# A change to a kernel

A Trainium2 kernel in raw Bass. Each change is traced through the code before it is run; then its result is given, and at the end why.

## The kernel

This version passes the check below. Parts that the changes do not touch are left out, as marked.

~~~python
from contextlib import ExitStack
import concourse.bass as bass
from concourse import mybir
ALU = mybir.AluOpType
ACT = mybir.ActivationFunctionType
AX_X = mybir.AxisListType.X
F32 = mybir.dt.float32
F32R = mybir.dt.float32r
P = 128
EPS = 1e-5
MASKED = -1e30
LOWEST = -3e38
GH = 4
HALF = 512
QUART = 256
# ... lines 16 to 19 left out
ERING = 8
SRING = 2
XB = 512
# ... lines 23 to 30 stand in the diff
Q, K = 0, 1
HIGH = (1, 0)
LOW = (0, 1)
QK_RING = 4
V_RING = 4
TURN_AT, TURN_AFTER = (23, 29, 33, 35), (7, 9, 10, 11)
TURN_AFTER_ALONE = (7, 8, 9, 10)
SPLIT_AT, SPLIT_LAST_AT = {37: 0, 38: 1, 39: 2}, 0
# ... lines 39 to 45 stand in the diff
O_COPY_AT = {10: (0, 0), 16: (0, 1), 0: (1, 2), 2: (1, 3)}
# ... lines 47 to 49 left out
RA = 256
# ... lines 51 to 60 left out
W2_SHIFT, W2_EARLY, W2_EARLY_AT = 4, 2, 36
PIECE_BODY = 13
# ... lines 63 to 72 left out
MAXES = (
# ... lines 74 to 83 left out
NMX = len(MAXES)
# ... lines 85 to 93 left out
assert sorted((qt, part) for chunks, _ in MAXES for qt, part, _, _ in chunks) == \
# ... lines 95 to 100 left out
    return None
# ... lines 102 to 111 stand in the diff
    eng.wait_ge(sem, value)
def build(nc, x, cond, Wqkv, Wproj, bproj, W1, b1, W2, b2, g1, be1, g2, be2, Wada, bada, out):
    B, T, D = x.shape
    H, HD = 16, 32
    F = W1.shape[1]
    KT = D // P
    FT = F // P
    ROWS = B * T
    QK3 = 3 * D
    SCALE = float(HD) ** -0.5
    IPB = H // GH
# ... lines 123 to 131 left out
    qk_dram = nc.dram_tensor("qk_split", (2, IPB, P, 2, ROWS), F32, kind="Internal").ap()
    v_dram = nc.dram_tensor("values", (ROWS, D), F32, kind="Internal").ap()
    o_dram = nc.dram_tensor("attended", (D, ROWS), F32, kind="Internal").ap()
    s_dram = nc.dram_tensor("sums", (H, ROWS), F32, kind="Internal").ap()
    mod_dram = nc.dram_tensor("modulation", (6, B, D), F32, kind="Internal").ap()
    with ExitStack() as keep:
        sems = {}
        def sem(name):
            if name not in sems:
                sems[name] = keep.enter_context(nc.semaphore(name))
            return sems[name]
        def sb(stack, name, shape, dt=F32):
            return stack.enter_context(nc.sbuf_tensor(name, shape, dt))
        def sb_full_low(stack, name, shape):
            with nc.sbuf_tensor(name + "_full", shape, F32) as full:
# ... lines 147 to 150 left out
        ident = sb(keep, "ident", [P, P])
        coef = sb(keep, "coef", [P, 4, B, KT])
        b1c = sb(keep, "b1c", [P, FT])
        gb = sb(keep, "gb", [P, 4, KT])
        power = sb(keep, "power", [P, NXR])
        att = ExitStack()
        wqkv_h = sb(att, "wqkv_h", [P, KT, QK3], F32R)
        wqkv, wqkv_l = sb_full_low(att, "wqkv", [P, KT, QK3])
        xin = sb(att, "xin", [P, NXR, D])
        xm_h = sb(att, "xm_h", [P, KT, XB], F32R)
        xm_l = sb(att, "xm_l", [P, KT, XB], F32R)
        qk_hl = sb(att, "qk_hl", [P, QK_RING, 2, XB])
        vout = sb(att, "vout", [P, V_RING, D])
        with nc.sbuf_tensor("wada", [P, 6, KT, D], F32) as wada:
            pass
        e = sb(att, "e", [P, ERING, GH, QUART])
        qst = sb(att, "qst", [P, 2, GH, HALF], F32R)
# ... lines 168 to 176 stand in the diff
        kst = sb(att, "kst", [P, GH, T + QUART], F32R)
        o_sb = sb(att, "o_sb", [P, 2, HALF])
        mask_q = sb(att, "mask_q", [P, 1, 1, P])
        sT = sb(att, "sT", [P, KT, B])
# ... lines 181 to 188 left out
        psS = psum(att, "psS", [P, GH, HALF])
        psT = psum(att, "psT", [P, 2, HALF])
        psA = psum(att, "psA", [P, 2, HALF])
# ... lines 192 to 234 left out
        qk_stored = [sem(f"qk_stored{s}") for s in range(QK_RING)]
        v_stored = [sem(f"v_stored{s}") for s in range(V_RING)]
        o_stored = [sem(f"o_stored{s}") for s in range(2)]
        A_NLO = A_NQK
# ... lines 239 to 241 left out
        wq_v = Wqkv.rearrange("(k p) n -> p k n", p=P)
        wa_v = Wada.rearrange("(k p) n -> p k n", p=P)
        W2_PIECES = FT // 2
        def w2_at(m):
# ... lines 246 to 251 stand in the diff
            i = u * 2 + ahead
            return i // IPB, i % IPB
        def score_bank(s, hp, with_a):
# ... lines 255 to 260 left out
        def ended(u, s, with_a, after_a):
            if s >= 0:
                return (u + AHEAD, item_ended(s)) if with_a and item_ended(s) is not None else None
            return (u - 1 + AHEAD, item_ended(s + BODY_STEPS)) if after_a and item_ended(s + BODY_STEPS) is not None \
                else None
        def item_bank(n, alone):
            return n % 2 if alone and n <= TURN_AFTER_ALONE[0] else 1
        def turn_bank(ia, k, alone):
            return 1 if not alone else 0 if ia > 0 else k % 2
        def key_cols(kt, par):
            c = P * kt + (T if kt < 2 and par else 0)
            return slice(c, c + P)
# ... lines 273 to 284 stand in the diff
                        wait(sp, sem("xn_ready"), ia)
                    else:
                        sp.wait_ge(sem("xm_lo"), ia * KT)
                    past(sp, "sp")
# ... lines 289 to 310 stand in the diff
                sp.wait_ge(sem("o_copied"), i * 4 + n + 1)
                past(sp, "sp")
                cols = bass.ds(b * T + QUART * (3 - n), QUART)
                sp.dma_start(o_dram[bass.ds(hg * P, P), cols], o_sb[:, n % 2, 0:QUART]).then_inc(o_stored[n % 2], 16)
                sp.dma_start(s_dram[bass.ds(hg * GH, GH), cols], o_sb[0:P:HD, n % 2, QUART:2 * QUART])\
                  .then_inc(o_stored[n % 2], 16)
            def load_rows(u, ahead, p, kind, tile, cols, done):
                b, hg = group(u, ahead)
# ... lines 319 to 331 left out
            def load_q(u, ahead, p):
                wait(sp, sem("scores_ready"), u * (2 * BODY_STEPS) + (ahead - 1) * (2 * NCH) + 4 * (LAST_SLOT[p] + 1))
                past(sp, "sp")
                c = QUART * (p % 2)
# ... lines 336 to 343 stand in the diff
                for tile, kind in ((kmx, K), (qmx, Q)):
                    src = qk_dram[kind, hg, :, HIGH[kind]] if isinstance(u, int) else \
                        qk_dram[kind, bass.ds(hg, 1), :, HIGH[kind]].rearrange("a p r -> (a p) r")
                    sp.dma_start(tile[:, ahead % 2, :].bitcast(F32), src[:, bass.ds(b * T, T)])\
                      .then_inc(max_loaded[ahead % 2], 16)
            def load_v(u, ahead):
                b, hg = group(u, ahead)
                for s in range(V_RING):
                    sp.wait_ge(v_stored[s], (b + 1) * (2 * A_NV // V_RING * 16))
                    past(sp, "sp")
                wait(sp, sem("pv_done"), u * BODY_SLOTS + (ahead - 1) * SLOTS)
# ... lines 355 to 383 stand in the diff
                wait(sp, sem("att_ready"), u)
# ... lines 385 to 395 left out
            def load_x_gate(u):
                wait(sp, sem("x1_based"), u)
                load_gate(gate1[:], 2, u, sem("gate1_loaded"))
                for dst, src in ((bias1[:, 0], bproj), (bias2[:, 0], b2)):
                    sp.dma_start(dst, src.partition_broadcast(P)).then_inc(sem("gate1_loaded"), 16)
                wait(sp, sem("turned2"), 2 * u)
                sp.dma_start(xc[:], x_rows[bass.ds(u * RA, RA)].rearrange("(r p) d -> p r d", p=P))\
                  .then_inc(sem("xc_loaded"), 16)
# ... lines 404 to 427 left out
                sp.wait_ge(sem("mod_stored"), 32)
                load_x_gate(0)
                load_gate2(0, 0)
            def w2_load(n):
                sp.dma_start(w2_piece(w2_full, n), w2_v[:, 2 * n:2 * n + 2, :]).then_inc(sem(f"w2_loaded{n}"), 16)
# ... lines 433 to 442 left out
            def body(u, with_a, with_ln, after_a, pieces):
                last = isinstance(u, int) and u == NU - 1
                for s in range(BODY_STEPS):
# ... lines 446 to 460 left out
                    if r in O_STORE_AT:
                        back, n = O_STORE_AT[r]
# ... lines 463 to 469 stand in the diff
                    if s in (1, 2, 3, 4) and s - 1 < pieces:
# ... lines 471 to 484 left out
            body(NU - 2, False, False, False, 4)
# ... lines 486 to 497 stand in the diff
                for par in range(2):
# ... lines 499 to 503 left out
                sp.wait_ge(sem(f"out_stored{par}"), 16 * (NA // 2))
# ... lines 505 to 531 stand in the diff
                    pe.wait_ge(sem("xn_ready"), ia + 1)
                if not alone:
                    pe.wait_ge(sem("a_copied"), (ia - 1) * A_ITEMS + TURN_AFTER[k])
                elif ia > 0 and k == 0:
                    pe.wait_ge(sem("a_copied"), (ia - 1) * A_ITEMS + TURN_AFTER_ALONE[0])
# ... lines 537 to 543 left out
            def a_item(ia, n, first, end, alone, turns):
                bank = item_bank(n, alone)
                if first == 0:
# ... lines 547 to 551 left out
                        pe.wait_ge(sem("a_copied"), ia * A_ITEMS)
                    elif alone and n <= TURN_AFTER_ALONE[0]:
                        pe.wait_ge(sem("a_copied"), ia * A_ITEMS + n - 1)
                    elif turns and n in TURN_AFTER:
                        pe.wait_ge(sem("a_modulated"), (ia + 1) * A_TURNS + TURN_AFTER.index(n) + 1)
                    else:
                        pe.wait_ge(sem("a_copied"), ia * A_ITEMS + n)
                for q in range(first, end):
                    k = q // 3
# ... lines 561 to 573 stand in the diff
                    mm.then_inc(sem("a_formed"), 1)
            def max_item(u, ahead, n):
                i = u * 2 + ahead
                if n == 0:
                    pe.wait_ge(max_loaded[ahead % 2], (u + ahead // 2 + 1) * 32)
                    wait(pe, sem("m_turned"), i)
                wait(pe, sem("max_reduced"), i * NMX + n)
                for qt, part, k0, w, col in placed(MAXES[n][0]):
                    for h in range(GH):
                        rows = slice(HD * h, HD * (h + 1))
                        mm = pe.matmul(psS[:, h, col:col + w], qmx[rows, ahead % 2, qt * P:(qt + 1) * P],
                                       kmx[rows, ahead % 2, k0:k0 + w], start=True, stop=True,
                                       skip_group_check=True)
                mm.then_inc(sem("max_formed"), 1)
            def max_turn(u, ahead):
                pe.wait_ge(sem("max_joined"), u * 2 + ahead + 1)
                pe.transpose(psS[0:GH * KTN, 0, 0:P], mxc[:].rearrange("p s h t -> p (s h t)"), ident[:])\
                  .then_inc(sem("max_turned"), 1)
# ... lines 592 to 669 left out
            def body(u, with_a, with_ln):
                last = isinstance(u, int) and u == NU - 1
                for s in range(BODY_STEPS):
# ... lines 673 to 680 left out
                    at = item_at(s) if with_a else None
                    late = s % 2 == 1 and at is not None and at[1] == 0
                    if at and not late and not ahead:
# ... lines 684 to 691 stand in the diff
# ... lines 692 to 703 left out
# ... lines 704 to 724 stand in the diff
# ... lines 725 to 776 left out
            for m in range(FT - OUT_LAG, FT):
# ... lines 778 to 788 stand in the diff
                ca, cb = (coef[:, w, b, k:k + 1] if isinstance(ia, int) else
                          coef[:, w, bass.ds(b, 1), k] for w in (0, 1))
# ... lines 791 to 803 stand in the diff
                c = s % NCH
                w = CHUNKS[c][3]
                if s % 2 == 0:
                    wait(act, sem("pv_done"), u * BODY_SLOTS + s // 2 - 2)
# ... lines 808 to 811 left out
            def o_copy(u, it, n):
                i = u * 2 + it
                wait(act, o_stored[n % 2], i * 64 + n // 2 * 32)
                act.wait_ge(sem("pv_done"), i * SLOTS + LAST_SLOT[3 - n] + 1)
                act.activation(o_sb[:, n % 2, :], psO, ACT.Copy).then_inc(sem("o_copied"), 1)
            def piece_high(u, q):
                n = (u - PIECE_BODY) * 4 + q
                act.wait_ge(sem(f"w1p_loaded{q}"), (u - PIECE_BODY + 1) * 16)
# ... lines 820 to 828 stand in the diff
                act.wait_ge(sem("m_turned"), u * 2 + ahead + 1)
                past(act, "act")
                act.dma_start(qst[96:97, half].rearrange("a j q -> a (j q)").bitcast(F32),
                              m_row[16 * half:16 * half + 16, :].bitcast(F32)).then_inc(m_loaded[half], 16)
# ... lines 833 to 851 left out
            def body(u, with_a, with_ln, after_a, pieces):
                last = isinstance(u, int) and u == NU - 1
                for s in range(BODY_STEPS):
                    h, r = divmod(s, NCH)
                    exps(u, s, with_a)
                    if r in O_COPY_AT:
# ... lines 858 to 865 stand in the diff
                        a_copy(u + AHEAD, item_ended(s), False)
# ... lines 867 to 870 left out
# ... lines 871 to 890 stand in the diff
# ... lines 891 to 917 left out
# ... lines 918 to 951 stand in the diff
            def ln_aggregate(ia):
                for r in range(NXR):
                    dve.wait_ge(sem("ln_stats"), ia * NXR + r + 1)
                    past(dve, "dve")
                    dve.bn_aggr(aggr[:, r], stats[:, r]).then_inc(sem("ln_aggr"), 1)
                dve.wait_ge(sem("ln_aggr"), ia * NXR + NXR)
                dve.tensor_scalar_add(veps[:], aggr[:, :, 1], EPS).then_inc(sem("ln_veps"), 1)
# ... lines 959 to 966 left out
            def layer_norm(ia):
# ... lines 968 to 973 stand in the diff
                dve.wait_ge(sem("a_modulated"), ia * A_TURNS + k + 1)
                if not (isinstance(ia, int) and ia == 0):
# ... lines 976 to 978 left out
                    else:
                        dve.wait_ge(sem("a_formed"), ia * A_ITEMS)
                high, low = (t[:, k].rearrange("p (r c) -> p r c", c=P) for t in (xm_h, xm_l))
                dve.tensor_copy(high, modulated(ia, k)).then_inc(sem("xm_hi"), 1)
# ... lines 983 to 993 stand in the diff
                chunks, diag = MAXES[n]
                if n == 0:
                    wait(dve, sem("max_joined"), i)
                dve.wait_ge(sem("max_formed"), i * NMX + n + 1)
                if diag is not None:
                    at = psS[:].rearrange("p h (j c) -> p h j c", c=P)[:, :, diag]
                    dve.tensor_tensor(at, at, mask_q[:].to_broadcast([P, GH, len(chunks), P]), ALU.add)\
                       .then_inc(sem("max_masked"), 1)
                    dve.wait_ge(sem("max_masked"), i * len(MASKED_PIECES) + MASKED_PIECES.index(n) + 1)
                for qt, part, _, w, col in placed(chunks):
                    reduce = dve.tensor_reduce(mx[:, part, :, qt], psS[:, :, col:col + w], AX_X, ALU.max)
                reduce.then_inc(sem("max_reduced"), 1)
            def max_join(u, ahead):
                i = u * 2 + ahead
                dve.wait_ge(sem("max_reduced"), i * NMX + NMX)
                first, second = (mx[:, part].rearrange("p h (s t) -> p s h t", s=2) for part in range(2))
                dve.tensor_tensor(mxc[:], first, second, ALU.max).then_inc(sem("max_joined"), 1)
            def max_row(u, ahead):
                i = u * 2 + ahead
                for s in range(2):
                    wait(dve, m_loaded[s], i * 16)
                dve.wait_ge(sem("max_turned"), i + 1)
                dve.tensor_copy(m_row[:], psS[0:GH * KTN, 0, 0:P]).then_inc(sem("m_turned"), 1)
            def body(u, with_a, with_ln, after_a):
                last = isinstance(u, int) and u == NU - 1
                for s in range(BODY_STEPS):
# ... lines 1020 to 1022 left out
                    if r == MAX_TURN_AT and not (last and h == 1):
                        max_row(u, h + 1)
                    if with_a and s == SPLIT_LAST_AT and not (isinstance(u, int) and u == 0):
# ... lines 1026 to 1033 stand in the diff
                    if item:
                        a_high(*item)
                    if with_ln and s in LN_STATS_AT:
                        ln_stats(u + AHEAD + 1, LN_STATS_AT.index(s))
                    if with_ln and s == LN_AGGR_AT:
                        ln_aggregate(u + AHEAD + 1)
# ... lines 1040 to 1080 stand in the diff
            body(NU - AHEAD - 1, True, False, True)
# ... lines 1082 to 1204 left out
        def _(pool):
            pool.memset(ident[:], 0.0).then_inc(sem("pool_set"), 1)
# ... lines 1207 to 1209 left out
            pool.affine_select(out=ident[:], in_=ident[:], compare_op=ALU.not_equal, fill=1.0, base=0,
                               pattern=[[-1, P]], channel_multiplier=1).then_inc(sem("ident_ready"), 1)
# ... lines 1212 to 1228 stand in the diff
                    pool.wait_ge(sem("exp_done"), (u * BODY_STEPS + s) * 2 + 2)
                    past(pool, "pool")
                    at = e[:, s % ERING, :, 0:P]
                    pool.affine_select(out=at, in_=at, compare_op=ALU.is_ge, fill=0.0, base=0,
                                       pattern=[[0, GH], [1, P]], channel_multiplier=-1).then_inc(sem("masked"), 1)
            def add(u, t):
                h, i = divmod(t, SLOTS)
                first, second, to = e[:, 2 * t % ERING], e[:, (2 * t + 1) % ERING], es[:, i % SRING]
# ... lines 1237 to 1257 left out
            def body(u, with_a, with_ln, after_a, pieces):
                for s in range(BODY_STEPS):
# ... lines 1260 to 1269 left out
                    for part in range(2):
                        q = PIECE_AT.get(s - PIECE_LOW_LAG - 2 * part)
# ... lines 1272 to 1283 stand in the diff
            past(pool, "pool")
# ... lines 1285 to 1334 left out
~~~

## The check

Each version is built for the chip and then run in the instruction-level simulator with its race detector on. The run must end, and the outputs must be finite and agree with the reference within bounds. A version can fail by a data race, a semaphore race, a deadlock, NaN or inf, wrong values, a read of memory that it has not written, or a refusal by the build. The simulator fills memory that was never written with NaN and refuses most reads of bytes that still belong to an earlier tile.

## Change 1, to the kernel above

~~~diff
--- before.py
+++ after.py
@@ -23,8 +23,8 @@
 NXR = XB // P
 AHEAD = 3
 A_TURNS = 4
-A_NV, A_NQK = 4, 8
-A_ITEMS = A_NV + A_NQK
+A_NQK, A_NV = 8, 4
+A_ITEMS = A_NQK + A_NV
 A_MM = 12
 A_SHARES = ((6, 0, 6), (2, 8, 2), (6, 0, 6), (1, 5, 1, 5), (2, 8, 2), (5, 1, 5, 1)) * 2
 A_STORE_LAG = 2
@@ -39,7 +39,10 @@
 LOAD_X_AT = (2, 3, 4, 5)
 LN_STATS_AT, LN_AGGR_AT, LN_NORM_AT = (8, 10, 12, 14), 15, (17, 18, 20, 21)
 MAX_AT = {1: (1, 3), 3: (1, 4), 5: (1, 5), 7: (1, 6), 9: (1, 7), 11: (1, 8)} | {15: (2, 0), 17: (2, 1), 19: (2, 2)}
-MAX_FIRST_AT = dict(enumerate([(1, n) for n in range(6)])) | {7: (1, 6), 9: (1, 7), 11: (1, 8)}
+MAX_ALONE_AT = {(1, 5): (0, 0), (1, 6): (0, 1), (1, 7): (0, 2), (1, 8): (0, 3), (1, 9): (0, 4), (1, 10): (0, 5),
+                (2, 0): (0, 6), (2, 1): (0, 7), (2, 3): (0, 8), (2, 6): (1, 0), (2, 8): (1, 1), (2, 10): (1, 2)}
+TURN_ALONE_AT, PLACE_ALONE_AT = (2, 5), (2, 7)
+MOD_FORM_AT, MOD_TURN_AT = 7, 9
 JOIN_AT, MAX_TURN_AT = 12, 13
 PLACE_AT = {15: (1, 1), 1: (0, 0)}
 LOAD_MAX_AT, LOAD_V_AT = 9, 12
@@ -102,10 +105,8 @@
 def item_ended(s):
     at = item_at(s) if s >= 0 else None
     return at[0] if at and at[2] == A_MM and at[1] < A_MM else None
-def max_at(u, h):
-    if isinstance(u, int) and u == 0 and h == 0:
-        return MAX_FIRST_AT | {r: piece for r, piece in MAX_AT.items() if piece[0] == 2}
-    return MAX_AT
+def mod_place(n, half):
+    return (32 * (2 * n + half), 0, 0) if n < 2 else (32 * (n - 2), 1, 256 * half)
 def wait(eng, sem, value):
     if isinstance(value, int) and value <= 0:
         return
@@ -168,9 +169,10 @@
         es = sb(att, "es", [P, SRING, GH, QUART])
         xn_first = es[:].rearrange("p s h q -> p (s h q)").rearrange("p (r d) -> p r d", r=NXR)
         with ExitStack() as setup:
-            bada_sb = sb(setup, "bada_sb", [B, 6, D])
-            mod = sb(setup, "mod", [B, 6, D])
-            csb = sb(setup, "csb", [B, 4, D])
+            bada_sb = sb(setup, "bada_sb", [P, 2, D])
+            mod = sb(setup, "mod", [P, 2, D])
+            csb = sb(setup, "csb", [B, D])
+            silu = sb(setup, "silu", [P, 3, KT * B])
         vst = sb(att, "vst", [P, 2, KTN, GH * HD])
         qmx = sb(att, "qmx", [P, 2, T], F32R)
         kmx = sb(att, "kmx", [P, 2, T], F32R)
@@ -246,6 +248,9 @@
             return (m + W2_SHIFT) % FT
         def w2_piece(t, n):
             return t[:, w2_at(2 * n):w2_at(2 * n) + 2, :]
+        def mod_turned(n, k):
+            at = mod_place(n, k // 2)[0]
+            return psS[:, at // 32, k * B:(k + 1) * B]
         def past(eng, name):
             eng.sem_inc(sem(f"past_{name}"), 1)
         def group(u, ahead):
@@ -273,12 +278,9 @@
         block = keep.enter_context(nc.Block())
         @block.sync
         def _(sp):
-            sp.dma_start(csb[:, 0], cond).then_inc(sem("cond_loaded"), 16)
-            sp.dma_start(bada_sb[:], bada.rearrange("(n d) -> n d", n=6).partition_broadcast(B))\
-              .then_inc(sem("bada_loaded"), 16)
-            for n, v in enumerate((g1, be1, g2, be2)):
-                sp.dma_start(gb[:, n], v).then_inc(sem("small_loaded"), 16)
-            sp.dma_start(b1c[:], b1).then_inc(sem("small_loaded"), 16)
+            sp.dma_start(csb[:], cond).then_inc(sem("cond_loaded"), 16)
+            for n in range(2):
+                sp.dma_start(wada[:, n], wa_v[:, :, n * D:(n + 1) * D]).then_inc(sem(f"wada_loaded{n}"), 16)
             def load_x(ia, r):
                 if r == 0:
                     if isinstance(ia, int) and ia <= AHEAD + 1:
@@ -289,22 +291,24 @@
                 sp.dma_start(xin[:, r], x_rows[bass.ds(ia * XB + r * P, P)]).then_inc(sem(f"x_loaded{r}"), 16)
             for r in range(NXR):
                 load_x(0, r)
-            for n in range(6):
+            for c in range(3):
+                sp.dma_start(wqkv[:, :, c * D:(c + 1) * D], wq_v[:, :, c * D:(c + 1) * D])\
+                  .then_inc(sem(f"wqkv_loaded{c}"), 16)
+            for r in range(NXR):
+                load_x(1, r)
+            for n in range(2, 6):
                 sp.dma_start(wada[:, n], wa_v[:, :, n * D:(n + 1) * D]).then_inc(sem(f"wada_loaded{n}"), 16)
-                if n == 1:
-                    for k in range(KT):
-                        sp.dma_start(wqkv[:, k], wq_v[:, k]).then_inc(sem(f"wqkv_loaded{k}"), 16)
-            def store_modulation(first, end):
-                sp.wait_ge(sem("mod_ready"), end)
+            def store_gates():
+                for n in (2, 5):
+                    at, part, _ = mod_place(n, 0)
+                    sp.wait_ge(sem("mod_ready"), n + 3)
+                    past(sp, "sp")
+                    sp.dma_start(mod_dram[n], mod[at:at + B, part]).then_inc(sem("mod_stored"), 16)
+            def a_store(ia, n):
+                sp.wait_ge(sem("a_lo_done"), ia * A_NLO + n + 1)
                 past(sp, "sp")
-                sp.dma_start(mod_dram[first:end].rearrange("n b d -> b n d"), mod[:, first:end])\
-                  .then_inc(sem("mod_stored"), 16)
-            def a_store(ia, n):
-                m = n - A_NV
-                sp.wait_ge(sem("a_lo_done"), ia * A_NLO + m + 1)
-                past(sp, "sp")
-                sp.dma_start(qk_dram[m // IPB, m % IPB, :, :, bass.ds(ia * XB, XB)],
-                             qk_hl[:, m % QK_RING]).then_inc(qk_stored[m % QK_RING], 16)
+                sp.dma_start(qk_dram[n % 2, n // 2, :, :, bass.ds(ia * XB, XB)],
+                             qk_hl[:, n % QK_RING]).then_inc(qk_stored[n % QK_RING], 16)
             def o_store(u, it, n):
                 i = u * 2 + it
                 b, hg = i // IPB, i % IPB
@@ -336,8 +340,12 @@
                 load_rows(u, ahead, p, Q, qst[:, p // 2], slice(c, c + QUART), q_loaded)
             def load_max(u, ahead):
                 b, hg = group(u, ahead)
-                for s in (hg,) if isinstance(u, int) else range(QK_RING):
-                    sp.wait_ge(qk_stored[s], (b + 1) * (2 * A_NQK // QK_RING * 16))
+                if isinstance(u, int) and u == 0 and ahead < 2:
+                    own = {2 * hg + kind: 2 + 1 for kind in (Q, K)}
+                else:
+                    own = dict.fromkeys(range(QK_RING), (b + 1) * (2 * A_NQK // QK_RING))
+                for s, stores in own.items():
+                    sp.wait_ge(qk_stored[s], stores * 16)
                     past(sp, "sp")
                 wait(sp, sem("max_formed"), u * (2 * NMX) + (ahead - 1) * NMX)
                 past(sp, "sp")
@@ -355,29 +363,32 @@
                 past(sp, "sp")
                 src = v_dram[bass.ds(b * T, T)].rearrange("(k p) c -> p k c", p=P)
                 sp.dma_start(vst[:, ahead % 2], src[:, :, bass.ds(hg * P, P)]).then_inc(v_loaded[ahead % 2], 16)
-            store_modulation(0, 2)
-            for r in range(NXR):
-                load_x(1, r)
-            for ia in range(2):
-                for n in range(A_NV, A_ITEMS):
-                    if n == A_NV + 3:
-                        for r in range(NXR):
-                            load_x(ia + 2, r)
-                    a_store(ia, n)
-                    if ia == 1 and n == A_NV + IPB:
-                        store_modulation(2, 6)
-                        sp.wait_ge(sem("mod_stored"), 32)
-                        sp.wait_ge(sem("mod_turned"), 6)
-                        load_max(0, 0)
+            for n in range(A_NQK):
+                a_store(0, n)
+                if n == 5:
+                    for r in range(NXR):
+                        load_x(2, r)
+            store_gates()
+            sp.wait_ge(sem("cond_turned"), 1)
+            for n in range(A_NQK):
+                a_store(1, n)
+                if n in (1, 3):
+                    load_max(0, n // 2)
+                if n == 5:
+                    for r in range(NXR):
+                        load_x(3, r)
             load_k(0, 0, 0)
             load_q(0, 0, 3)
             for p in (1, 2, 3):
                 load_k(0, 0, p)
             for p in (2, 1):
                 load_q(0, 0, p)
-            load_max(0, 1)
+            for n in range(2):
+                a_store(AHEAD - 1, n)
+            sp.wait_ge(sem("mod_stored"), 32)
+            sp.wait_ge(sem("mod_turned"), 2)
             load_v(0, 0)
-            for n in range(A_NV, A_ITEMS):
+            for n in range(2, A_NQK):
                 a_store(AHEAD - 1, n)
             def load_attended(u):
                 rows = bass.ds(u * RA, RA)
@@ -463,7 +474,7 @@
                         if not (isinstance(u, int) and u == 0 and h < back):
                             o_store(u, h - back, n)
                     item = ended(u, s - A_STORE_LAG, with_a, after_a)
-                    if item and item[1] >= A_NV:
+                    if item and item[1] < A_NQK:
                         a_store(*item)
                     if with_ln and s in LOAD_X_AT:
                         load_x(u + AHEAD + 1, LOAD_X_AT.index(s))
@@ -486,12 +497,14 @@
             body(NU - 1, False, False, False, 2)
             o_store(NU - 1, 1, 2)
             sp.wait_ge(sem("pv_done"), NIT * SLOTS)
-            for n in range(W2_EARLY, W2_PIECES):
+            for n in range(W2_EARLY, W2_PIECES // 2):
+                w2_load(n)
+            load_x_gate(1)
+            for n in range(W2_PIECES // 2, W2_PIECES):
                 w2_load(n)
             o_store(NU - 1, 1, 3)
             for n in range(2):
                 sp.wait_ge(o_stored[n], 64 * NIT)
-            load_x_gate(1)
             during(0, 0, False, True)
             during(1, 1, True, True)
             with sp.Fori(1, NA // 2 - 1) as uu:
@@ -505,27 +518,34 @@
         @block.tensor
         def _(pe):
             pe.wait_ge(sem("ident_ready"), 1)
+            pe.wait_ge(sem("cond_loaded"), 16)
+            for k in range(KT):
+                mm = pe.transpose(psA[:, 0, k * B:(k + 1) * B], csb[:, k * P:(k + 1) * P], ident[0:B, 0:B])
+            mm.then_inc(sem("cond_turned"), 1)
             pe.wait_ge(sem("silu_ready"), 1)
-            for k in range(KT):
-                mm = pe.transpose(psA[:, 0, k * B:(k + 1) * B], csb[:, 3, k * P:(k + 1) * P], ident[0:B, 0:B])
-            mm.then_inc(sem("cond_turned"), 1)
-            pe.wait_ge(sem("cond_copied"), 1)
             def modulation(first, end):
-                for n in range(first, end + 1):
-                    if n < end:
-                        pe.wait_ge(sem(f"wada_loaded{n}"), 16)
-                        wait(pe, sem("mod_ready"), n - 1)
-                        for k in range(KT):
-                            mm = pe.matmul(psT[0:B, n % 2, :], sT[:, k, :], wada[:, n, k, :],
-                                           start=(k == 0), stop=(k == KT - 1))
-                        mm.then_inc(sem("mod_formed"), 1)
-                    if n > first:
-                        pe.wait_ge(sem("mod_ready"), n)
-                        for k in range(KT):
-                            c = ((n - 1) * KT + k) * B
-                            mm = pe.transpose(psS[:, int(n > 2), c:c + B], mod[:, n - 1, k * P:(k + 1) * P], ident[0:B, 0:B])
-                        mm.then_inc(sem("mod_turned"), 1)
+                for n in range(first, end):
+                    pe.wait_ge(sem(f"wada_loaded{n}"), 16)
+                jobs = [(n, half) for n in range(first, end) for half in range(2)] if first == 0 else \
+                    [(n, None) for n in range(first, end)]
+                for k in range(KT):
+                    for n, half in jobs:
+                        at, part, c = mod_place(n, half or 0)
+                        cols = slice(0, D) if half is None else slice(256 * half, 256 * (half + 1))
+                        w = cols.stop - cols.start
+                        mm = pe.matmul(psT[at:at + B, part, c:c + w], sT[:, k, :], wada[:, n, k, cols],
+                                       start=(k == 0), stop=(k == KT - 1), skip_group_check=True)
+                mm.then_inc(sem("mod_formed"), 1)
+            def mod_turn(shift, scale, ready):
+                pe.wait_ge(sem("mod_ready"), ready)
+                for n in (shift, scale):
+                    for k in range(KT):
+                        at, part, first = mod_place(n, k // 2)
+                        mm = pe.transpose(mod_turned(n, k), mod[at:at + B, part, first + k % 2 * P:first + (k % 2 + 1) * P],
+                                          ident[at:at + B, at:at + B])
+                mm.then_inc(sem("mod_turned"), 1)
             modulation(0, 2)
+            mod_turn(0, 1, 4)
             def a_turn(ia, k, alone):
                 bank = turn_bank(ia, k, alone)
                 if k == 0:
@@ -561,13 +581,14 @@
                     if n == 0 and q % 3 == 0:
                         pe.wait_ge(sem("xm_lo"), ia * KT + k + 1)
                     ends = dict(start=(q == 0), stop=(q == A_MM - 1), skip_group_check=True)
-                    if n < A_NV:
-                        a, w = ((xm_h, wqkv_h), (xm_h, wqkv_l), (xm_l, wqkv_h))[q % 3]
-                        mm = pe.matmul(psA[:, bank, :], a[:, k, n * P:(n + 1) * P], w[:, k, 2 * D:3 * D], **ends)
-                    else:
-                        m = n - A_NV
+                    if n < A_NQK:
+                        m = n % 2 * IPB + n // 2
                         a, w = ((xm_h, wqkv_h), (xm_l, wqkv_h), (xm_h, wqkv_l))[q % 3]
                         mm = pe.matmul(psA[:, bank, :], w[:, k, m * P:(m + 1) * P], a[:, k, :], **ends)
+                    else:
+                        m = n - A_NQK
+                        a, w = ((xm_h, wqkv_h), (xm_h, wqkv_l), (xm_l, wqkv_h))[q % 3]
+                        mm = pe.matmul(psA[:, bank, :], a[:, k, m * P:(m + 1) * P], w[:, k, 2 * D:3 * D], **ends)
                     if n == A_ITEMS - 1 and q % 3 == 2 and k < KT - 1:
                         mm.then_inc(sem("xm_freed"), 1)
                 if end == A_MM and first < A_MM:
@@ -684,8 +705,8 @@
                         a_item(u + AHEAD, *at, False, with_ln)
                     if r == MAX_TURN_AT and not (last and h == 1):
                         max_turn(u, h + 1)
-                    if r in max_at(u, h):
-                        d, n = max_at(u, h)[r]
+                    if r in MAX_AT:
+                        d, n = MAX_AT[r]
                         if not (last and h + d >= 2):
                             max_item(u, h + d, n)
                     if s % 2 == 1 and not (isinstance(u, int) and u == 0 and s == 1):
@@ -704,21 +725,25 @@
             for k in range(A_TURNS):
                 a_turn(0, k, True)
             for ia in range(AHEAD):
-                if ia == 0:
-                    pe.wait_ge(sem("wqkv_lo"), KT // 2)
-                    pe.wait_ge(sem("wqkv_lo_pool"), KT // 2)
-                if ia == 1:
-                    modulation(2, 6)
                 for n in range(A_ITEMS):
+                    if ia == 0 and n < 2:
+                        pe.wait_ge(sem("wqkv_lo"), n + 1)
+                    if ia == 0 and n == A_NQK:
+                        pe.wait_ge(sem("wqkv_lo_pool"), KT)
                     a_item(ia, n, 0, A_MM, True, False)
-                    if ia == AHEAD - 1:
-                        if n == 0:
-                            pe.wait_ge(sem("coef_ready"), 2)
-                        if 0 < n <= NMX:
-                            max_item(0, 0, n - 1)
+                    if (ia, n) == (0, MOD_FORM_AT):
+                        modulation(2, 6)
+                    if (ia, n) == (0, MOD_TURN_AT):
+                        mod_turn(3, 4, 8)
+                    if (ia, n) in MAX_ALONE_AT:
+                        ahead, piece = MAX_ALONE_AT[ia, n]
+                        if (ahead, piece) == (0, 0):
+                            pe.wait_ge(sem("coef_ready"), 2 * KT)
+                        max_item(0, ahead, piece)
+                    if (ia, n) == TURN_ALONE_AT:
+                        max_turn(0, 0)
                     if n in TURN_AFTER_ALONE:
                         a_turn(ia + 1, TURN_AFTER_ALONE.index(n), True)
-            max_turn(0, 0)
             pe.wait_ge(sem("kst_set"), 1)
             pe.wait_ge(sem("ones_set"), 1)
             body(0, True, True)
@@ -778,11 +803,21 @@
                 mlp_out(NA - 1, m)
         @block.scalar
         def _(act):
-            act.wait_ge(sem("cond_loaded"), 16)
-            act.activation(csb[:, 1], csb[:, 0], ACT.Exp, scale=-1.0).then_inc(sem("cond_exp"), 1)
+            def load_bada(n, half):
+                at, part, c = mod_place(n, half or 0)
+                cols = slice(n * D, (n + 1) * D) if half is None else slice(n * D + 256 * half, n * D + 256 * (half + 1))
+                act.dma_start(bada_sb[at:at + B, part, c:c + cols.stop - cols.start], bada[cols].partition_broadcast(B))\
+                   .then_inc(sem(f"bada_loaded{part}"), 16)
+            for n in range(2):
+                for half in range(2):
+                    load_bada(n, half)
+            for n, v in enumerate((g1, be1, g2, be2)):
+                act.dma_start(gb[:, n], v).then_inc(sem("small_loaded"), 16)
             act.wait_ge(sem("cond_turned"), 1)
-            act.activation(sT[:].rearrange("p k b -> p (k b)"), psA[:, 0, 0:KT * B], ACT.Copy)\
-               .then_inc(sem("cond_copied"), 1)
+            act.activation(silu[:, 0], psA[:, 0, 0:KT * B], ACT.Exp, scale=-1.0).then_inc(sem("cond_exp"), 1)
+            act.dma_start(b1c[:], b1).then_inc(sem("small_loaded"), 16)
+            for n in range(2, 6):
+                load_bada(n, None)
             def a_modulate(ia, k, alone):
                 b = ia // 2
                 act.wait_ge(sem("a_turned"), ia * A_TURNS + k + 1)
@@ -791,13 +826,13 @@
                 act.activation(modulated(ia, k), psA[:, turn_bank(ia, k, alone), :].rearrange("p (r c) -> p r c", c=P),
                                ACT.Identity, scale=ca, bias=cb).then_inc(sem("a_modulated"), 1)
             def a_copy(ia, n, alone):
-                if n < A_NV:
-                    wait(act, v_stored[n % V_RING], (ia * (A_NV // V_RING) + n // V_RING) * 16)
-                    dst, src = vout[:, n % V_RING], psA[:, item_bank(n, alone), :]
+                if n < A_NQK:
+                    wait(act, qk_stored[n % QK_RING], (ia * (A_NQK // QK_RING) + n // QK_RING) * 16)
+                    dst, src = qk_hl[:, n % QK_RING, LOW[n % 2]], psA[:, item_bank(n, alone), :]
                 else:
-                    m = n - A_NV
-                    wait(act, qk_stored[m % QK_RING], (ia * (A_NQK // QK_RING) + m // QK_RING) * 16)
-                    dst, src = qk_hl[:, m % QK_RING, LOW[m // IPB]], psA[:, item_bank(n, alone), :]
+                    m = n - A_NQK
+                    wait(act, v_stored[m % V_RING], (ia * (A_NV // V_RING) + m // V_RING) * 16)
+                    dst, src = vout[:, m % V_RING], psA[:, item_bank(n, alone), :]
                 act.wait_ge(sem("a_formed"), ia * A_ITEMS + n + 1)
                 act.activation(dst, src, ACT.Copy).then_inc(sem("a_copied"), 1)
             def exps(u, s, with_a):
@@ -820,9 +855,10 @@
                 act.activation(wa_h[:, bass.ds(n, 1)], wa[:, bass.ds(n, 1)], ACT.Copy)\
                    .then_inc(sem("w1p_hi"), 1)
             def v_store(ia, n):
+                m = n - A_NQK
                 act.wait_ge(sem("a_copied"), ia * A_ITEMS + n + 1)
                 past(act, "act")
-                act.dma_start(v_dram[bass.ds(ia * XB + n * P, P)], vout[:, n]).then_inc(v_stored[n], 16)
+                act.dma_start(v_dram[bass.ds(ia * XB + m * P, P)], vout[:, m]).then_inc(v_stored[m], 16)
             def place_max(u, ahead, half):
                 wait(act, sem("scores_ready"),
                      u * (2 * BODY_STEPS) + (ahead - 1) * (2 * NCH) + 4 * (LAST_SLOT[2 * half] + 1))
@@ -858,8 +894,9 @@
                         back, n = O_COPY_AT[r]
                         if not (isinstance(u, int) and u == 0 and h < back):
                             o_copy(u, h - back, n)
-                    if with_a and item_ended(s - 1) is not None and item_ended(s - 1) < A_NV:
-                        v_store(u + AHEAD, item_ended(s - 1))
+                    item = ended(u, s - 1, with_a, after_a)
+                    if item and item[1] >= A_NQK:
+                        v_store(*item)
                     if r in PLACE_AT and not (last and h + PLACE_AT[r][0] == 2):
                         place_max(u, h + PLACE_AT[r][0], PLACE_AT[r][1])
                     if with_a and item_ended(s) is not None:
@@ -871,20 +908,32 @@
                     if last and s == FIRST_MODULATE_AT:
                         act.wait_ge(sem("small_loaded"), 5 * 16)
                         modulate2(0, 0)
-            for k in range(KT):
-                act.wait_ge(sem(f"wqkv_loaded{k}"), 16)
-                act.activation(wqkv_h[:, k, :], wqkv[:, k, :], ACT.Copy).then_inc(sem("wqkv_hi"), 1)
-            act.wait_ge(sem("coef_ready"), 1)
+            def wqkv_high(c):
+                act.wait_ge(sem(f"wqkv_loaded{c}"), 16)
+                cols = slice(c * D, (c + 1) * D)
+                act.activation(wqkv_h[:, :, cols], wqkv[:, :, cols], ACT.Copy).then_inc(sem("wqkv_hi"), 1)
+            def a_high_alone(ia, n):
+                act.wait_ge(sem("a_copied"), ia * A_ITEMS + n + 1)
+                act.activation(qk_hl[:, n % QK_RING, HIGH[n % 2]].bitcast(F32R), qk_hl[:, n % QK_RING, LOW[n % 2]],
+                               ACT.Copy).then_inc(sem("qk_hi"), 1)
+            wqkv_high(0)
+            act.wait_ge(sem("coef_ready"), KT)
             for k in range(A_TURNS):
                 a_modulate(0, k, True)
+            for c in (1, 2):
+                wqkv_high(c)
             for ia in range(AHEAD):
                 for n in range(A_ITEMS):
                     a_copy(ia, n, True)
-                    if 0 < n <= A_NV:
+                    if n < A_NQK:
+                        a_high_alone(ia, n)
+                    if n > A_NQK:
                         v_store(ia, n - 1)
                     if n in TURN_AFTER_ALONE:
                         a_modulate(ia + 1, TURN_AFTER_ALONE.index(n), True)
-            place_max(0, 0, 1)
+                    if (ia, n) == PLACE_ALONE_AT:
+                        place_max(0, 0, 1)
+                v_store(ia, A_ITEMS - 1)
             body(0, True, True, False, 0)
             with act.Fori(1, NU - AHEAD - 1) as u:
                 body(u, True, True, True, 0)
@@ -918,34 +967,34 @@
         @block.vector
         def _(dve):
             dve.memset(mx[:], LOWEST).then_inc(sem("mx_set"), 1)
-            dve.memset(kst[96:97].bitcast(F32), -1.0).then_inc(sem("kst_set"), 1)
             dve.wait_ge(sem("cond_exp"), 1)
-            dve.tensor_scalar_add(csb[:, 1], csb[:, 1], 1.0).then_inc(sem("silu_step"), 1)
+            dve.tensor_scalar_add(silu[:, 0], silu[:, 0], 1.0).then_inc(sem("silu_step"), 1)
             dve.wait_ge(sem("silu_step"), 1)
-            dve.reciprocal(csb[:, 2], csb[:, 1]).then_inc(sem("silu_step"), 1)
+            dve.reciprocal(silu[:, 1], silu[:, 0]).then_inc(sem("silu_step"), 1)
             dve.wait_ge(sem("silu_step"), 2)
-            dve.tensor_tensor(csb[:, 3], csb[:, 0], csb[:, 2], ALU.mult).then_inc(sem("silu_ready"), 1)
-            def wqkv_low(k):
-                dve.wait_ge(sem("wqkv_hi"), k + 1)
-                dve.tensor_tensor(wqkv_l[:, k, :], wqkv[:, k, :], wqkv_h[:, k, :].bitcast(F32),
+            dve.tensor_tensor(sT[:].rearrange("p k b -> p (k b)"), psA[:, 0, 0:KT * B], silu[:, 1], ALU.mult)\
+               .then_inc(sem("silu_ready"), 1)
+            def wqkv_low(c):
+                dve.wait_ge(sem("wqkv_hi"), c + 1)
+                cols = slice(c * D, (c + 1) * D)
+                dve.tensor_tensor(wqkv_l[:, :, cols], wqkv[:, :, cols], wqkv_h[:, :, cols].bitcast(F32),
                                   ALU.subtract).then_inc(sem("wqkv_lo"), 1)
-            dve.wait_ge(sem("bada_loaded"), 16)
-            def modulation(first, end):
-                for n in range(first, end):
-                    dve.wait_ge(sem("mod_formed"), n + 1)
-                    dve.tensor_tensor(mod[:, n], psT[0:B, n % 2, :], bada_sb[:, n], ALU.add)\
-                       .then_inc(sem("mod_ready"), 1)
+            def modulation(part, w):
+                dve.wait_ge(sem(f"bada_loaded{part}"), 4 * 16)
+                dve.wait_ge(sem("mod_formed"), part + 1)
+                for at in range(0, P, 32):
+                    dve.tensor_tensor(mod[at:at + B, part, 0:w], psT[at:at + B, part, 0:w], bada_sb[at:at + B, part, 0:w],
+                                      ALU.add).then_inc(sem("mod_ready"), 1)
             def coefficients(c, shift, scale):
-                dve.wait_ge(sem("mod_turned"), 2 + 4 * c)
-                turned = psS[:, c, 0:6 * KT * B].rearrange("p (n k b) -> p n k b", n=6, k=KT)
+                dve.wait_ge(sem("mod_turned"), c + 1)
                 for k in range(KT):
                     for w in range(2):
-                        dve.tensor_scalar(coef[:, 2 * c + w, :, k], turned[:, scale, k, :], 1.0,
+                        dve.tensor_scalar(coef[:, 2 * c + w, :, k], mod_turned(scale, k), 1.0,
                                           gb[:, 2 * c + w, k:k + 1], ALU.add, ALU.mult).then_inc(sem("coef_step"), 1)
                 dve.wait_ge(sem("coef_step"), 2 * KT * (c + 1))
-                dve.tensor_tensor(coef[:, 2 * c + 1].rearrange("p b k -> p k b"),
-                                  coef[:, 2 * c + 1].rearrange("p b k -> p k b"), turned[:, shift], ALU.add)\
-                   .then_inc(sem("coef_ready"), 1)
+                for k in range(KT):
+                    dve.tensor_tensor(coef[:, 2 * c + 1, :, k], coef[:, 2 * c + 1, :, k], mod_turned(shift, k), ALU.add)\
+                       .then_inc(sem("coef_ready"), 1)
             def ln_stats(ia, r):
                 dve.wait_ge(sem(f"x_loaded{r}"), 16 * (ia + 1))
                 dve.bn_stats(stats[:, r], xin[:, r]).then_inc(sem("ln_stats"), 1)
@@ -968,6 +1017,8 @@
                 for r in range(NXR):
                     ln_stats(ia, r)
                 ln_aggregate(ia)
+                if ia == 0:
+                    modulation(0, 256)
                 for r in range(NXR):
                     normalise(ia, r)
             def a_split(ia, k):
@@ -983,11 +1034,9 @@
                 dve.wait_ge(sem("xm_hi"), ia * KT + k + 1)
                 dve.tensor_tensor(low, modulated(ia, k), high.bitcast(F32), ALU.subtract).then_inc(sem("xm_lo"), 1)
             def a_high(ia, n):
-                if n >= A_NV:
-                    m = n - A_NV
+                if n < A_NQK:
                     dve.wait_ge(sem("a_copied"), ia * A_ITEMS + n + 1)
-                    dve.tensor_copy(qk_hl[:, m % QK_RING, HIGH[m // IPB]].bitcast(F32R),
-                                    qk_hl[:, m % QK_RING, LOW[m // IPB]])\
+                    dve.tensor_copy(qk_hl[:, n % QK_RING, HIGH[n % 2]].bitcast(F32R), qk_hl[:, n % QK_RING, LOW[n % 2]])\
                        .then_inc(sem("qk_hi"), 1)
             def max_item(u, ahead, n):
                 i = u * 2 + ahead
@@ -1026,8 +1075,8 @@
                         a_split(u + AHEAD, KT - 1)
                     if with_ln and s in SPLIT_AT:
                         a_split(u + AHEAD + 1, SPLIT_AT[s])
-                    if r in max_at(u, h):
-                        d, n = max_at(u, h)[r]
+                    if r in MAX_AT:
+                        d, n = MAX_AT[r]
                         if not (last and h + d >= 2):
                             max_item(u, h + d, n)
                     item = ended(u, s - 1, with_a, after_a)
@@ -1040,41 +1089,38 @@
                     if with_ln and s in LN_NORM_AT:
                         normalise(u + AHEAD + 1, LN_NORM_AT.index(s))
             layer_norm(0)
-            modulation(0, 1)
-            wqkv_low(0)
-            modulation(1, 2)
             dve.wait_ge(sem("small_loaded"), 5 * 16)
             coefficients(0, 0, 1)
-            wqkv_low(2)
+            wqkv_low(0)
             for k in range(KT):
                 a_split(0, k)
+            wqkv_low(1)
+            dve.wait_ge(sem("mx_set"), 1)
+            dve.wait_ge(sem("masks_ready"), 1)
             for ia in range(AHEAD):
-                if ia == 1:
-                    modulation(2, 6)
-                    coefficients(1, 3, 4)
                 for n in range(A_ITEMS):
+                    if (ia, n) in MAX_ALONE_AT:
+                        max_item(0, *MAX_ALONE_AT[ia, n])
+                    if (ia, n) == TURN_ALONE_AT:
+                        max_join(0, 0)
+                        max_row(0, 0)
                     if n == 3 and ia < AHEAD - 1:
                         layer_norm(ia + 1)
-                    if n == 0 and ia == AHEAD - 1:
+                    if (ia, n) == (0, MOD_FORM_AT + 1):
+                        modulation(1, D)
+                    if (ia, n) == (1, 0):
+                        coefficients(1, 3, 4)
+                    if (ia, n) == (AHEAD - 1, 2):
+                        for r in range(NXR):
+                            ln_stats(AHEAD, r)
+                        ln_aggregate(AHEAD)
+                    if (ia, n) == (AHEAD - 1, 4):
                         for r in range(NXR):
                             normalise(AHEAD, r)
                     if n == A_ITEMS - 1:
                         for k in range(KT - 1):
                             a_split(ia + 1, k)
-                    a_high(ia, n)
-                    if ia == AHEAD - 1:
-                        if n == 0:
-                            dve.wait_ge(sem("mx_set"), 1)
-                            dve.wait_ge(sem("masks_ready"), 1)
-                        if 0 < n <= NMX:
-                            max_item(0, 0, n - 1)
                 a_split(ia + 1, KT - 1)
-                if ia == AHEAD - 2:
-                    for r in range(NXR):
-                        ln_stats(AHEAD, r)
-                    ln_aggregate(AHEAD)
-            max_join(0, 0)
-            max_row(0, 0)
             body(0, True, True, False)
             with dve.Fori(1, NU - AHEAD - 1) as u:
                 body(u, True, True, True)
@@ -1212,17 +1258,20 @@
             pool.memset(ones[:], 1.0).then_inc(sem("ones_set"), 1)
             pool.affine_select(out=mask_q[:, 0, 0], in_=mask_q[:, 0, 0], compare_op=ALU.is_ge, fill=MASKED, base=0,
                                pattern=[[-1, P]], channel_multiplier=1).then_inc(sem("masks_ready"), 1)
+            pool.wait_ge(sem("ones_set"), 1)
+            pool.wait_ge(sem("masks_ready"), 1)
+            pool.memset(kst[96:97].bitcast(F32), -1.0).then_inc(sem("kst_set"), 1)
+            pool.wait_ge(sem("kst_set"), 1)
             def low(dst, full, high):
                 return pool.tensor_tensor(dst, full, high.bitcast(F32), ALU.subtract)
             def a_rstd(ia):
                 pool.wait_ge(sem("ln_veps"), ia + 1)
                 pool.tensor_tensor(rstd[:], veps[:], power[:], ALU.pow).then_inc(sem("ln_rstd"), 1)
             def a_low(ia, n):
-                if n >= A_NV:
-                    m = n - A_NV
-                    pool.wait_ge(sem("qk_hi"), ia * A_NQK + m + 1)
-                    at = qk_hl[:, m % QK_RING, LOW[m // IPB]]
-                    pool.tensor_tensor(at.bitcast(F32R), at, qk_hl[:, m % QK_RING, HIGH[m // IPB]],
+                if n < A_NQK:
+                    pool.wait_ge(sem("qk_hi"), ia * A_NQK + n + 1)
+                    at = qk_hl[:, n % QK_RING, LOW[n % 2]]
+                    pool.tensor_tensor(at.bitcast(F32R), at, qk_hl[:, n % QK_RING, HIGH[n % 2]],
                                        ALU.subtract).then_inc(sem("a_lo_done"), 1)
             def mask(u, s):
                 if s % NCH in DIAG:
@@ -1272,12 +1321,13 @@
                         if q is not None and q < pieces:
                             piece_low(u, q, part)
             a_rstd(0)
-            for k in (1, 3):
-                pool.wait_ge(sem("wqkv_hi"), k + 1)
-                low(wqkv_l[:, k, :], wqkv[:, k, :], wqkv_h[:, k, :]).then_inc(sem("wqkv_lo_pool"), 1)
+            pool.wait_ge(sem("wqkv_hi"), 3)
+            for k in range(KT):
+                low(wqkv_l[:, k, 2 * D:3 * D], wqkv[:, k, 2 * D:3 * D], wqkv_h[:, k, 2 * D:3 * D])\
+                    .then_inc(sem("wqkv_lo_pool"), 1)
             for ia in range(AHEAD):
                 for n in range(A_ITEMS):
-                    if n == (3 if ia < AHEAD - 1 else 0):
+                    if n == 3:
                         a_rstd(ia + 1)
                     a_low(ia, n)
             pool.wait_ge(sem("xm_lo"), (AHEAD + 1) * KT)
~~~

### Trace

1. Hunks in order.
- Constants: items 0-7 become q/k, items 8-11 become v. `MAX_ALONE_AT`, `TURN_ALONE_AT`, `PLACE_ALONE_AT`, `MOD_FORM_AT`, `MOD_TURN_AT` are new. `mod_place` replaces `max_at`.
- Setup tiles: `bada_sb`, `mod` become [P,2,D], `csb` becomes [B,D], `silu` is new. `mod_turned(n,k)` names psS bank `at // 32`.
- SP: load order, `wqkv` loaded by column third, `store_gates`, `a_store` index, `load_max` waits, prologue order, `load_x_gate(1)` moved up.
- PE: transposes raw `csb`, `modulation` by quadrant of psT, `mod_turn`, item order, prologue with max pieces.
- ACT: `bada`, `gb`, `b1c` DMAs, Exp from psA, `a_copy`, `v_store`, `wqkv_high`, `a_high_alone`, `place_max` moved.
- DVE: silu, `wqkv_low`, `modulation`, `coefficients`, `a_high`, prologue order.
- Pool: `kst` memset, `a_low`, `wqkv_l` v third, `a_rstd` at n == 3.

2. Shapes. `w[:, k, 2*D:3*D]` fills a psA bank of 512, so D = 512, KT = 4, IPB = 4. A batch is two blocks (`b = ia // 2`), T = 1024.

3. Condition path. PE transposes `csb` into psA bank 0 after `cond_loaded`. ACT reads it after `cond_turned`; DVE reads it after `cond_exp` and two `silu_step` waits, so the two readers never overlap. The next PE write to psA follows `silu_ready`. `sT` = x / (1+exp(-x)), one PSUM input. Closed by those waits.

4. Modulation 0-1. Places: (0,0,0), (32,0,0), (64,0,0), (96,0,0). Four groups share psT bank 0 in different quadrants. The Trainium skill, PSUM page, states that `first_mm` clears bits per bank and quadrant, so they are independent when B ≤ 32; B is not printed. `load_bada` fills the same places, four DMAs per part: `bada_loaded0` = 64 and `bada_loaded1` = 64, matching `4 * 16`. DVE reads columns 0:256 of part 0, all written. `mod_ready` reaches 4, and `mod_turn(0, 1, 4)` waits for 4.

5. `mod_turn`. For n = 0, k = 0,1 read partition 0, columns 0:128 and 128:256, into psS bank 0; k = 2,3 read partition 32 into bank 1; n = 1 uses banks 2, 3. Each row tile has its own bank. For n = 3: (32,1,0) and (32,1,256), bank 1; n = 4: bank 2. Row tiles at 96 with `ident[96:96+B, ...]` start on a legal tile position. `coefficients(1,3,4)` waits `mod_turned` ≥ 2. PE's first max piece waits `coef_ready` ≥ 8, the count of 2 × KT adds. The second `mod_turn` overwrites banks 1, 2 after `mod_ready` 8, which DVE raises after `coefficients(0,...)`; item 0 also depends on `coef_ready` 4 through ACT.

6. `store_gates`. `mod_ready` 5 is the at = 0 add (n = 2), 8 is the at = 96 add (n = 5). Waits are n + 3 = 5 and 8; each value has one producer in DVE order. `mod_stored` ends at 32.

7. Are setup tiles aliased with `vst`, `qmx`, `kmx`, `kst`? They are freed, and allocation reuses the space. Per partition: `bada_sb` 0-4096, `mod` 4096-8192, `csb` 8192-10240, `silu` up to 10240 + 48·B. `vst` is 2 × 8 × 128 × 4 = 8192 bytes, covering `bada_sb` and `mod`. `qmx` then covers `csb` and `silu`. `load_v(0,0)` waits `mod_stored` 32 and `mod_turned` 2. `load_max(0,0)` follows `cond_turned` and stores that descend from `silu_ready`. `kst` starts at 8192 + 16384 = 24576, beyond setup for B ≤ 32, so the early Pool memset touches nothing live.

8. `wada` is freed and overlaid by `e` (32 KiB) and `qst` (16 KiB). `load_q` and `place_max(0,0,1)` write `qst` after items of block 1 or 2, which follow PE's `modulation(2,6)` at (0,7). `load_q(0,0,3)` follows `a_store(1,7)`, whose `a_formed` increment comes from a later matmul. The Trainium skill, TensorE page, states that matmuls end in program order, which closes it.

9. Ring counts. Slot n % 4 gets two stores per block. `a_copy(1,0)` waits slot 0 ≥ 32; `a_copy(1,4)` waits ≥ 48. `load_max(0,0)`: hg = 0, slots 0, 1 ≥ 48, the stores of (0,0),(0,4),(1,0) and (0,1),(0,5),(1,1). SP issues the fourth store only afterwards, so 48 is unambiguous. `load_max(0,1)`: slots 2, 3, likewise after `a_store(1,3)`. `load_max(0,2)` waits 64 on all slots; where it sits against block-2 stores depends on left-out lines, but at most one store per slot is in flight. DRAM index `[n % 2, n // 2]` matches weight column `m = n % 2 * IPB + n // 2`.

10. Weights. Item 0 (m = 0) waits `wqkv_lo` 1, the q third; item 1 (m = 4, columns 512+) waits 2; item 8 waits `wqkv_lo_pool` 4. `wqkv_hi` counts 1, 2, 3 in ACT order. DVE's `wqkv_low(1)` waits for ACT, which needs nothing later from DVE. The layout of `sb_full_low` is left out.

11. Deadlock on x loads? `load_x(1)` waits `xn_ready` 1. `layer_norm(0)` now holds `modulation(0,256)`, needing `wada` 0-1, issued earlier on SP. `load_x(2)` follows `a_store(0,5)` and needs `normalise(1)`, at DVE's (0,3). `store_gates` needs DVE (0,8), PE (0,7), ACT copies through 6, stores 0-2: all earlier. `load_x(3)` needs `layer_norm(2)` at (1,3), ahead of the max pieces.

12. Deadlock in block 2? SP issues `a_store(2,0)`, `(2,1)`, then `load_v(0,0)` needing `v_stored` 32, raised by `v_store(1,11)` before block 2. `load_k`/`load_q` for ahead 0 wait on negative counts and on left-out lines of `load_rows`. DVE's `ln_aggregate(3)` at (2,2), Pool's `a_rstd(3)` at n = 3 after `a_low(2,2)`, DVE's `normalise(3)` at (2,4), PE's `a_turn(3,0)` after item 7: a chain, no cycle. `max_turn` at (2,5) needs `max_join`, whose pieces ended at (2,3). Piece (1,0) waits `m_turned` 1, from `max_row(0,0)`.

13. Piece counts. Item 0: nine pieces in the prologue. Item 1: 0-2 in the prologue, 3-8 in `MAX_AT`. That equals NMX = 9.

14. Normalised rows. `normalise(3)` writes a buffer whose definition is left out, and its waits with it. `layer_norm(ia+1)` for blocks 1, 2 stays at n == 3; block 3 moves later, not earlier.

15. `qk_hl`. `a_high_alone` waits `a_copied` on its own engine. HIGH is rewritten only after `a_copy`'s `qk_stored` wait. In the body DVE raises `qk_hi`, for item 0 of block 3 after `a_copied`, which follows ACT's prologue; DVE's increments come long after ACT's last `qk_hi` at (2,7), with `a_copied` increments of later activations between.

16. `v_store` in the body. Item 11 may end at the last step; `ended(u, s-1, ...)` carries it into the next body by `after_a`. `vout[:, m]` reuse waits `v_stored[m]`. Bank waits in `a_item` are indexed by n and do not depend on kind.

17. `load_x_gate(1)` moves ahead of `o_store(NU-1,1,3)`. It waits `x1_based` 1 and `turned2` 2. If those need attended rows for u = 0 loaded in `during`, it would hang; the producers and the place of `load_attended(0)` are left out. `modulate2(0,0)` runs inside the last body, which points to block 0 starting before this point.

18. Weighing. No printed line shows a fault. The riskiest new accesses are the early `qmx` load over `csb`/`silu`, closed by `cond_turned` and the store chain, and `load_max` at 48, closed by SP order. Steps 14 and 17 rest on unseen lines. The forecast is a pass.

Verdict before the run: it passes the check (chance of passing: 62 in 100).

### Result

The version passed the check. It also gave the right result on a Trainium2 chip.

## Why change 1 passed

A near version failed with a data race:

~~~text
PsumBankConflict: PSUM bank conflict (core 0): PE WRITE(psS) and the earlier PE WRITE(psS) both use PSUM bank 0, partitions 0-31, and nothing orders them: the earlier instruction is PE instruction #22 and engine PE is only synchronized with PE instructions through #20. PSUM collision: two Tensor Engine matmuls from different row tiles (stationary operands at SBUF partitions 0 and 32, tiling mode 32x128) write the same PSUM bank quadrant (partitions 0-127 and 0-127) without ordering. The PE array runs different row tiles of one tiling mode concurrently; on trn2 this is NRT error 1004 (PSUM_COLLISION) at 4 or more fp32 columns per matmul and silently wrong sums at 1-2 columns.
[cut]
~~~

From that version to this one (the hunks that bear on the fault; one other is left out):

~~~diff
--- before.py
+++ after.py
@@ -249,4 +249,7 @@
         def w2_piece(t, n):
             return t[:, w2_at(2 * n):w2_at(2 * n) + 2, :]
+        def mod_turned(n, k):
+            at = mod_place(n, k // 2)[0]
+            return psS[:, at // 32, k * B:(k + 1) * B]
         def past(eng, name):
             eng.sem_inc(sem(f"past_{name}"), 1)
@@ -534,16 +537,14 @@
                                        start=(k == 0), stop=(k == KT - 1), skip_group_check=True)
                 mm.then_inc(sem("mod_formed"), 1)
-            def mod_turn(c, shift, scale, ready):
+            def mod_turn(shift, scale, ready):
                 pe.wait_ge(sem("mod_ready"), ready)
                 for n in (shift, scale):
                     for k in range(KT):
                         at, part, first = mod_place(n, k // 2)
-                        col = (n * KT + k) * B
-                        mm = pe.transpose(psS[:, c, col:col + B],
-                                          mod[at:at + B, part, first + k % 2 * P:first + (k % 2 + 1) * P],
+                        mm = pe.transpose(mod_turned(n, k), mod[at:at + B, part, first + k % 2 * P:first + (k % 2 + 1) * P],
                                           ident[at:at + B, at:at + B])
                 mm.then_inc(sem("mod_turned"), 1)
             modulation(0, 2)
-            mod_turn(0, 0, 1, 4)
+            mod_turn(0, 1, 4)
             def a_turn(ia, k, alone):
                 bank = turn_bank(ia, k, alone)
@@ -734,9 +735,9 @@
                         modulation(2, 6)
                     if (ia, n) == (0, MOD_TURN_AT):
-                        mod_turn(1, 3, 4, 8)
+                        mod_turn(3, 4, 8)
                     if (ia, n) in MAX_ALONE_AT:
                         ahead, piece = MAX_ALONE_AT[ia, n]
                         if (ahead, piece) == (0, 0):
-                            pe.wait_ge(sem("coef_ready"), 2)
+                            pe.wait_ge(sem("coef_ready"), 2 * KT)
                         max_item(0, ahead, piece)
                     if (ia, n) == TURN_ALONE_AT:
@@ -987,13 +988,12 @@
             def coefficients(c, shift, scale):
                 dve.wait_ge(sem("mod_turned"), c + 1)
-                turned = psS[:, c, 0:6 * KT * B].rearrange("p (n k b) -> p n k b", n=6, k=KT)
                 for k in range(KT):
                     for w in range(2):
-                        dve.tensor_scalar(coef[:, 2 * c + w, :, k], turned[:, scale, k, :], 1.0,
+                        dve.tensor_scalar(coef[:, 2 * c + w, :, k], mod_turned(scale, k), 1.0,
                                           gb[:, 2 * c + w, k:k + 1], ALU.add, ALU.mult).then_inc(sem("coef_step"), 1)
                 dve.wait_ge(sem("coef_step"), 2 * KT * (c + 1))
-                dve.tensor_tensor(coef[:, 2 * c + 1].rearrange("p b k -> p k b"),
-                                  coef[:, 2 * c + 1].rearrange("p b k -> p k b"), turned[:, shift], ALU.add)\
-                   .then_inc(sem("coef_ready"), 1)
+                for k in range(KT):
+                    dve.tensor_tensor(coef[:, 2 * c + 1, :, k], coef[:, 2 * c + 1, :, k], mod_turned(shift, k), ALU.add)\
+                       .then_inc(sem("coef_ready"), 1)
             def ln_stats(ia, r):
                 dve.wait_ge(sem(f"x_loaded{r}"), 16 * (ia + 1))
~~~

The most exposed place is `mod_turn`. `mod_place` puts the rows of `mod` at partitions 0, 32, 64 and 96, so its back-to-back transposes come from different row tiles with no wait between them. The Trainium skill, PSUM page, states that different row tiles must not write one bank at the same time and that software must order them. The message states the same rule.

`mod_turned` keeps it right: `psS[:, at // 32, k * B:(k + 1) * B]` picks the bank from the source partition. `mod_turn(0, 1, 4)` sends partitions 0, 32, 64, 96 to banks 0-3, and `mod_turn(3, 4, 8)` sends 32 and 64 to banks 1 and 2. `coefficients` reads through the same function.

The near version wrote `psS[:, c, col:col + B]`, one bank per call. The 4 `csb` transposes and 16 modulation matmuls make 20 instructions, matching "through #20". So #22 is likely n = 0, k = 1 from partition 0, and the later write k = 2 from partition 32, both in bank 0. Its `mod_turn(1, 3, 4, 8)` would mix partitions 32 and 64 in bank 1 (not in the part of the message printed here).

The kernel before the change also shared a bank, but every transpose read partitions `0:B`, a single row tile.

The trace in hindsight. Step 5 decided it: "Each row tile has its own bank." Step 18 ranked other accesses as riskier than this one.

Step 11 miscounts in "ACT copies through 6, stores 0-2". Item 7 waits `a_copied` ≥ 7 − 1 = 6, which is copies 0-5, and those need stores 0-1. The absence of a cycle stands.

These steps rested on left-out lines or a guess: 4 (B), 7 and 8 (allocator reuse), 9 (the place of `load_max(0,2)`), 10 (`sb_full_low`), 12 (`load_rows`, `LAST_SLOT`), 14 and 17. The pass settles the hang doubted in step 17 and shows no race at step 14's buffer.

To carry over. When a change spreads a matmul's or transpose's SBUF operands over start partitions 0, 32, 64 and 96, list the source partition and PSUM bank of each back-to-back PE instruction. Different row tiles of one tiling mode must not write the same PSUM bank quadrant unordered: give them different banks, or put a wait or an explicit drain between them.
